# A change to a kernel

A Trainium2 kernel in raw Bass. Each change is traced through the code before it is run; then its result is given, and at the end why.

## The inputs

From the reference program:

~~~python
kernel_name = 'mk_lm_tower_d4_tok_ids256_r4_b9722d'
~~~

The reference program's inputs, by name, type and shape:

~~~text
x: int32 [4, 512]
mask_BSS_b0_1: bool [4, 512, 512]
fside_BSS_rel_dist: float32 [4, 512, 512]
L0_tok_atom_embed: float32 [100, 64]
L0_tok_neighbor_embed: float32 [100, 64]
L0_tok_w_rd: float32 [64]
L0_tok_w1: float32 [128, 64]
L0_tok_b1: float32 [64]
L0_tok_gamma: float32 [64]
L0_tok_beta: float32 [64]
L0_tok_w2: float32 [64, 64]
L0_tok_b2: float32 [64]
L0_attn_Wks: float32 [8, 64, 32]
L0_attn_Wqs: float32 [8, 64, 32]
L0_attn_Wvs: float32 [8, 64, 64]
L0_attn_Wo: float32 [8, 64, 64]
L0_ffn_gate_w: float32 [64, 16]
L0_ffn_gate_b: float32 [16]
L0_ffn_w1: float32 [16, 64, 128]
L0_ffn_b1: float32 [16, 128]
L0_ffn_w2: float32 [16, 128, 64]
L0_ffn_b2: float32 [16, 64]
L0_ffn_gamma: float32 [64]
L0_ffn_beta: float32 [64]
L1_attn_Wq: float32 [64, 64]
L1_attn_Wk: float32 [64, 64]
L1_attn_Wv: float32 [64, 64]
L1_ffn_W_gat: float32 [64, 16]
L1_ffn_att_src: float32 [4, 4]
L1_ffn_att_dst: float32 [4, 4]
L1_ffn_b_gat: float32 [16]
L1_ffn_ln_gamma: float32 [16]
L1_ffn_ln_beta: float32 [16]
L1_ffn_W1: float32 [4, 64, 128]
L1_ffn_b1: float32 [4, 128]
L1_ffn_W2: float32 [4, 128, 64]
L1_ffn_b2: float32 [4, 64]
L1_ffn_edge_index: int32 [2, 262144]
L2_attn_W_qkv: float32 [192, 64]
L2_attn_b_qkv: float32 [192]
L2_attn_kln_w: float32 [16, 1, 4]
L2_attn_kln_b: float32 [16, 1, 4]
L2_attn_vln_w: float32 [16, 1, 4]
L2_attn_vln_b: float32 [16, 1, 4]
L2_attn_W_proj: float32 [64, 64]
L2_attn_b_proj: float32 [64]
L2_ffn_router_w: float32 [8, 64]
L2_ffn_w1: float32 [8, 64, 64]
L2_ffn_b1: float32 [8, 64]
L2_ffn_w2: float32 [8, 64, 64]
L2_ffn_b2: float32 [8, 64]
L3_attn_Q: float32 [8, 32, 64]
L3_attn_K: float32 [8, 32, 64]
L3_attn_VO: float32 [8, 64, 64]
L3_ffn_ln1_w: float32 [64]
L3_ffn_ln2_w: float32 [64]
L3_ffn_wq: float32 [64, 64]
L3_ffn_wk: float32 [32, 64]
L3_ffn_wv: float32 [32, 64]
L3_ffn_wo: float32 [64, 64]
L3_ffn_router_w: float32 [8, 64]
L3_ffn_w1: float32 [8, 170, 64]
L3_ffn_w2: float32 [8, 64, 170]
L3_ffn_w3: float32 [8, 170, 64]
~~~

## The kernel

This version passes the check below. Parts that the changes do not touch are left out, as marked.

~~~python
from contextlib import ExitStack, nullcontext
import numpy as np
import concourse.bass as bass
from concourse import mybir
F32 = mybir.dt.float32
BF16 = mybir.dt.bfloat16
I32 = mybir.dt.int32
F8 = mybir.dt.float8e5
U8 = mybir.dt.uint8
U32 = mybir.dt.uint32
ALU = mybir.AluOpType
ACT = mybir.ActivationFunctionType
AX = mybir.AxisListType
P = 128
B, S, D = 4, 512, 64
NT = B * S // P
TB = S // P
N = B * S
# ... lines 19 to 25 left out
        self.sem = ctx.enter_context(nc.semaphore(name))
        self.count = 0
def bc(ap, axis, n):
    shape = list(ap.shape)
    shape.insert(axis, n)
    return ap.unsqueeze(axis).to_broadcast(shape)
# ... lines 32 to 69 left out
def _program(nc, T, out, ctx):
# ... lines 71 to 73 left out
    PS = ctx.enter_context(nc.psum_tensor("PS", [P, 8, 512], F32))
    PSh = PS[:].rearrange("p b n -> p (b n)").bitcast(BF16).rearrange("p (b n) -> p b n", b=8)
    H = sb("H", [P, NT, D])
    X = sb("X", [P, NT, D])
    XT2 = sb("XT2", [P, N])
    XT = XT2[0:D, :]
# ... lines 80 to 83 left out
    C, a = {}, 0
    for n, w in CONSTS.items():
        C[n] = Cc[:, a:a + w]
        a += w
    W = {}
# ... lines 89 to 108 left out
    def part(at, shape, dt=F32, rows=P):
        words = int(np.prod(shape)) * (1 if dt == U8 else 4) // 4
        v = arena[0:rows, at:at + words]
        if dt != F32:
            v = v.bitcast(dt)
        names = "abcdef"[:len(shape)]
        if len(shape) > 1:
            v = v.rearrange(f"p ({' '.join(names)}) -> p {' '.join(names)}", **{n: k for n, k in zip(names, shape)})
        return v
    identh = sb("identh", [P, P], BF16)
# ... lines 119 to 154 left out
    def softmax_attention(nh, G, batch, project, vo_src, vo_of, values, dst, scale, entered, ones=1.0, causal=False, rope=None, after=None, weights=None):
# ... lines 156 to 191 left out
        bank = lambda u: 2 * (number[u] % 3)
# ... lines 193 to 215 left out
        queries = lambda c: slice(c * P, S) if causal else slice(0, S)
        rr = lambda h: slice(h * hr, (h + 1) * hr)
        half = lambda j: slice(j * D, (j + 1) * D)
        with nc.Block() as block:
            @block.tensor
            def _(eng):
# ... lines 222 to 307 left out
                def unread(n, a=6):
                    for _ in range(n):
                        nc.tensor.matmul(PS[:, a, :], identh[:], bc(identh[:], 1, TB), start=True, stop=True, skip_group_check=True)
# ... lines 311 to 375 left out
                    nc.scalar.copy(MT[:, g % 2, :], PSh[:, bank(("T", g, 0)), 0:S]).then_inc(max_ready.sem, 1)
# ... lines 377 to 572 left out
    def linked_attentions(first, second, entered, after, block, before, weights, rope, masks, crossing):
# ... lines 574 to 620 left out
        bank = lambda u: 2 * (number[u] % 3)
# ... lines 622 to 650 left out
        queries = lambda g, c: slice(c * P, S) if late(g) else slice(0, S)
        rr = lambda h: slice(h * hr, (h + 1) * hr)
        half = lambda j: slice(j * D, (j + 1) * D)
        with nullcontext():
            @block.tensor
            def _(eng):
# ... lines 657 to 757 left out
                def unread(n, a=6):
                    for _ in range(n):
                        nc.tensor.matmul(PS[:, a, :], identh[:], bc(identh[:], 1, TB), start=True, stop=True, skip_group_check=True)
# ... lines 761 to 832 left out
                    nc.scalar.copy(MT[:, g % 2, :], PSh[:, bank(("T", g, 0)), 0:S]).then_inc(max_ready.sem, 1)
# ... lines 834 to 1036 left out
    turned = Signal(ctx, nc, "keys_turned")
# ... lines 1038 to 1043 left out
    def linear_attention(G, batch, project, vo_src, vo_of, values, dst, eps):
# ... lines 1045 to 1062 left out
        bank = lambda u: 2 * (number[u] % 3)
# ... lines 1064 to 1067 left out
        half = lambda j: slice(j * D, (j + 1) * D)
# ... lines 1069 to 1079 left out
        with nc.Block() as block:
# ... lines 1081 to 1085 left out
            def _(eng):
# ... lines 1087 to 1139 left out
                def unread(n, a):
                    for _ in range(n):
                        nc.tensor.matmul(PS[:, a, :], identh[:], bc(identh[:], 1, TB), start=True, stop=True, skip_group_check=True)
# ... lines 1143 to 1294 left out
    def experts(E, T, w1, w2, act_fn, gate, base, dst, b1, b2, aside=None, block=None, entered=None, between=None, after=None, keeps_turn=False):
# ... lines 1296 to 1304 left out
        half = lambda n: slice((n % 2) * D, (n % 2 + 1) * D)
        ends = lambda k: 0 <= k < PAIRS and tiles[2 * k + 1][1] == T - 1
        with nullcontext(block) as block:
# ... lines 1308 to 1401 left out
            def _(eng):
                v = nc.vector
                for k in range(PAIRS + 2 * LAG):
                    if ends(k - 2 * LAG):
                        b = tiles[2 * (k - 2 * LAG)][0]
                        y = slice(b * TB, (b + 1) * TB)
                        turned = PS[:, out_banks(b)[1], :].rearrange("p (t m d) -> p t m d", m=2, d=D)
# ... lines 1409 to 1447 left out
    def experts_by_gated_inputs(w1, w3, w2, pick, base, dst, entered):
# ... lines 1449 to 1456 left out
        half = lambda n: slice((n % 2) * D, (n % 2 + 1) * D)
# ... lines 1458 to 1466 left out
        with nullcontext():
# ... lines 1468 to 1546 left out
            def _(eng):
                for j in range(U + 1):
# ... lines 1549 to 1559 left out
                    if j >= 1 and steps[j - 1][1] == SPB - 1:
# ... lines 1561 to 1564 left out
                        nc.scalar.copy(OT[:, b % 2, :], PS[:, out_banks(b)[0], :]).then_inc(out_copied.sem, 1)
            @block.vector
            def _(eng):
                def gate_inputs(m):
# ... lines 1569 to 1572 left out
                    nc.vector.tensor_tensor(XG[:, m % 4, :], XT2[:, b * S:(b + 1) * S], PS[:, 4, :], ALU.mult).then_inc(inputs_gated.sem, 1)
                for m in items(0):
                    gate_inputs(m)
                for j in range(U + 2):
# ... lines 1577 to 1593 left out
                    if 2 <= j <= U + 1 and steps[j - 2][1] == SPB - 1:
                        b = steps[j - 2][0]
                        y = slice(b * TB, (b + 1) * TB)
                        turned = PS[:, out_banks(b)[1], :].rearrange("p (t m d) -> p t m d", m=2, d=D)
                        eng.wait_ge(turned_done.sem, t0 + b + 1)
                        nc.vector.tensor_tensor(dst[:, y, :], turned[:, :, 0], base[:, y, :], ALU.add).then_inc(half_added.sem, 1)
                        eng.wait_ge(half_added.sem, f0 + b + 1)
                        nc.vector.tensor_tensor(dst[:, y, :], turned[:, :, 1], dst[:, y, :], ALU.add).then_inc(out_added.sem, 1)
# ... lines 1602 to 1661 left out
    ET = sb("ET", [D, N])
    Y = sb("Y", [P, NT, D])
    R = sb("R", [P, NT, D])
    KVm = sb("KVm", [D, B, D])
# ... lines 1666 to 1668 left out
    row = lambda n: W["r_" + n][:]
    NF = XT
    EPP = EDGES // P
# ... lines 1672 to 1744 left out
    def opening():
        with nc.Block() as block:
# ... lines 1747 to 1759 left out
            def _(eng):
                v = nc.gpsimd
                eng.wait_ge(first_in.sem, 16 * (2 + len(FIRST)))
                v.tensor_copy(identh[:], ident).then_inc(made.sem, 1)
                v.tensor_scalar(notident[:], ident, -1.0, 1.0, ALU.mult, ALU.add).then_inc(made.sem, 1)
                v.tensor_copy(pickh[:], C["pick"]).then_inc(made.sem, 1)
                v.tensor_copy(causalh[:], C["causal"]).then_inc(made.sem, 1)
# ... lines 1767 to 1779 left out
                v.tensor_copy(pairsh[:].rearrange("p (e d) -> p e d", d=D), bc(C["pick"], 2, D)).then_inc(made.sem, 1)
# ... lines 1781 to 1783 left out
            def _(eng):
# ... lines 1785 to 1811 left out
                def joined(c):
                    tiles = slice(c * 8, (c + 1) * 8)
                    eng.wait_ge(joint_done.sem, c + 1)
                    v.tensor_tensor(Y[:, tiles, :], PS[:, 4 + c, :].rearrange("p (t n) -> p t n", n=D), bc(row("tok_b1"), 1, 8), ALU.add).then_inc(joint_out.sem, 1)
                def tokens(c):
                    tiles = slice(c * 8, (c + 1) * 8)
                    eng.wait_ge(token_done.sem, c + 1)
                    v.tensor_tensor(H[:, tiles, :], PS[:, 4 + c, :].rearrange("p (t n) -> p t n", n=D), bc(row("tok_b2"), 1, 8), ALU.add).then_inc(token_out.sem, 1)
# ... lines 1820 to 1825 left out
                v.tensor_scalar(OH[:], ids[:], C["col"][0:ATOMS], None, ALU.is_equal).then_inc(ids_hot.sem, 1)
# ... lines 1827 to 1847 left out
                v.reduce_sum(st[:, 0, :], Y[:], axis=AX.X).then_inc(spread_out.sem, 1)
# ... lines 1849 to 1852 left out
                v.tensor_tensor(tA[:], Y[:], bc(st[:, 1, :], 2, D), ALU.subtract).then_inc(spread_out.sem, 1)
# ... lines 1854 to 1866 left out
                v.tensor_tensor(X[:], X[:], bc(row("tok_gamma"), 1, NT), ALU.mult).then_inc(spread_out.sem, 1)
                eng.wait_ge(spread_out.sem, 9)
                v.tensor_tensor(X[:], X[:], bc(row("tok_beta"), 1, NT), ALU.add).then_inc(spread_out.sem, 1)
# ... lines 1870 to 1953 left out
            def _(eng):
# ... lines 1955 to 1957 left out
                for c in range(4):
                    eng.wait_ge(embedded.sem, c + 1)
                    nc.scalar.copy(ET[:, c * S:(c + 1) * S], PS[0:D, c, :]).then_inc(embed_out.sem, 1)
                for c in range(2):
                    eng.wait_ge(near_done.sem, c + 1)
                    nc.scalar.copy(NB[:, c * 8:(c + 1) * 8, :], PS[:, 4 + c, :].rearrange("p (t n) -> p t n", n=D)).then_inc(near_out.sem, 1)
                eng.wait_ge(keyed.sem, 5)
                def bins_out(m):
                    eng.wait_ge(binned.sem, 2 * m + 2)
                    for e in range(4):
                        own = slice(32 * e, 32 * e + 32)
                        nc.scalar.copy(counted_sets[own, 4 * m:4 * m + 4], PS[own, 6 + m % 2, :].rearrange("p (g n) -> p g n", n=P)[:, :, own]).then_inc(binned_out.sem, 1)
                for b in range(B):
                    eng.wait_ge(near_summed.sem, b + 1)
                    nc.scalar.activation(NF[:, b * S:(b + 1) * S], PS[0:D, b, :], ACT.Identity, bias=0.0, scale=w("w_rd")).then_inc(near_copied.sem, 1)
# ... lines 1973 to 1980 left out
                for c in range(4):
                    eng.wait_ge(lit_turned.sem, c + 1)
                    nc.scalar.copy(XT[:, c * S:(c + 1) * S], PS[0:D, c, :]).then_inc(lit_copied.sem, 1)
# ... lines 1984 to 1991 left out
    norm_steps = [Signal(ctx, nc, "norm_steps_q%d" % q) for q in range(4)]
# ... lines 1993 to 2001 left out
    turned_copied = Signal(ctx, nc, "turned_copied")
# ... lines 2003 to 2007 left out
    class Norm:
        def __init__(self, src, dst, eps=LN_EPS, center=True, gamma=None, beta=None, plus=None):
            self.src, self.dst, self.eps, self.center, self.gamma, self.beta, self.plus = src, dst, eps, center, gamma, beta, plus
            self.done = (5 if center else 3) + (gamma is not None) + (beta is not None)
            self.steps = self.done + (plus is not None)
    class Entering:
# ... lines 2014 to 2026 left out
        def begin(self, eng, q, i):
            if self.begins[i]:
                eng.wait_ge(norm_steps[q].sem, self.base[q] + self.begins[i])
            return self.norms[i], self.base[q] + self.begins[i], slice(q * TB, (q + 1) * TB)
        def sums(self, eng, q, i):
# ... lines 2032 to 2034 left out
            nc.vector.reduce_sum(st[:, 0, tq], m.src[:, tq], axis=AX.X).then_inc(norm_steps[q].sem, 1)
            eng.wait_ge(norm_steps[q].sem, n + 1)
            nc.vector.tensor_scalar(st[:, 1, tq], st[:, 0, tq], -1.0 / D, None, ALU.mult).then_inc(norm_steps[q].sem, 1)
        def centre(self, eng, q, i):
            m, n, tq = self.begin(eng, q, i)
            x = m.src[:, tq]
            if m.center:
                x = tA[:, tq]
                eng.wait_ge(norm_steps[q].sem, n + 2)
                nc.gpsimd.tensor_tensor(x, m.src[:, tq], bc(st[:, 1, tq], 2, D), ALU.add).then_inc(norm_steps[q].sem, 1)
                n += 3
                eng.wait_ge(norm_steps[q].sem, n)
            nc.gpsimd.tensor_tensor(tB[:, tq], x, x, ALU.mult).then_inc(norm_steps[q].sem, 1)
        def root(self, eng, q, i):
            m, n, tq = self.begin(eng, q, i)
            n += 4 if m.center else 1
            eng.wait_ge(norm_steps[q].sem, n)
            nc.vector.reduce_sum(st[:, 2, tq], tB[:, tq], axis=AX.X).then_inc(norm_steps[q].sem, 1)
            eng.wait_ge(norm_steps[q].sem, n + 1)
            nc.vector.tensor_scalar(st[:, 2, tq], st[:, 2, tq], 1.0 / D, m.eps, ALU.mult, ALU.add).then_inc(norm_steps[q].sem, 1)
        def apply(self, eng, q, i):
# ... lines 2056 to 2058 left out
            eng.wait_ge(norm_steps[q].sem, n)
            v.tensor_tensor(st[:, 3, tq], st[:, 2, tq], C["power"], ALU.pow).then_inc(norm_steps[q].sem, 1)
            n += 1
            eng.wait_ge(norm_steps[q].sem, n)
            v.tensor_tensor(m.dst[:, tq], tA[:, tq] if m.center else m.src[:, tq], bc(st[:, 3, tq], 2, D), ALU.mult).then_inc(norm_steps[q].sem, 1)
            for by, op in ((m.gamma, ALU.mult), (m.beta, ALU.add)):
                if by is not None:
                    n += 1
                    eng.wait_ge(norm_steps[q].sem, n)
                    v.tensor_tensor(m.dst[:, tq], m.dst[:, tq], bc(by, 1, TB), op).then_inc(norm_steps[q].sem, 1)
            if m.plus is not None:
                eng.wait_ge(norm_steps[q].sem, n + 1)
                to, l, r = m.plus
                v.tensor_tensor(to[:, tq], l[:, tq], r[:, tq], ALU.add).then_inc(norm_steps[q].sem, 1)
        def normed(self, eng, q):
            eng.wait_ge(norm_steps[q].sem, self.base[q] + self.ready)
# ... lines 2075 to 2083 left out
        def turned_out(self, eng, q, a):
            eng.wait_ge(tiles_turned.sem, self.t0 + q + 1)
            nc.scalar.copy(XT2[:, q * S:(q + 1) * S], PS[:, a, :]).then_inc(turned_copied.sem, 1)
    def entry(norms=(), turned=None, proj=(), gates=None, products=None, scales=(), late=False, aside=None, block=None, then=None, beside=None, early=None):
        quarter = lambda q: slice(q * TB, (q + 1) * TB)
# ... lines 2089 to 2100 left out
        bank = lambda j, h: 4 + 2 * (h if single else j)
        column = lambda t: t % 8 // 2 if single else t // 2
        with (nc.Block() if block is None else nullcontext(block)) as block:
# ... lines 2104 to 2112 left out
            def _(eng):
# ... lines 2114 to 2141 left out
                def projection(h):
                    eng.wait_ge(quarter_projected.sem, q0 + (2 * h + 2 if single else 4))
                    for j, (_, width, dst, bias) in enumerate(proj):
# ... lines 2145 to 2149 left out
                        else:
                            v.tensor_tensor(d, p, bc(bc(bias, 1, 2), 1, 4), ALU.add).then_inc(projection_out.sem, 1)
# ... lines 2152 to 2174 left out
                half = lambda h: slice(8 * h, 8 * h + 8)
                count = list(gv)
# ... lines 2177 to 2234 left out
                        when[h]["both"] = did(h, v.tensor_tensor(g, g, m, ALU.add))
# ... lines 2236 to 2240 left out
                        when[h]["both"] = did(h, v.tensor_tensor(g, g, term((i - 8) // 2), ALU.subtract))
# ... lines 2242 to 2257 left out
            def _(eng):
                if norms:
                    nc.scalar.activation(idle[:, 0:1], C["eps"][:, 0:1], ACT.Sqrt).then_inc(table_set.sem, 1)
                for k in range(NS + 3):
                    for q in reversed(range(4)):
# ... lines 2263 to 2267 left out
                        if i == energy:
                            if m.center or n:
                                eng.wait_ge(norm_steps[q].sem, nv[q] + first[n] + i)
                            nc.scalar.activation(tB[:, tq], tA[:, tq] if m.center else m.src[:, tq], ACT.Square).then_inc(norm_roots[q].sem, 1)
                        if i == energy + 1:
                            eng.wait_ge(norm_steps[q].sem, nv[q] + first[n] + i)
                            nc.scalar.activation(st[:, 3, tq], st[:, 2, tq], ACT.Sqrt, bias=C["eps"][:, 0:1] if m.eps == LN_EPS else C["eps"][:, 1:2], scale=1.0 / D).then_inc(norm_roots[q].sem, 1)
                if products is not None:
                    eng.wait_ge(products_done.sem, p0 + 1)
                    nc.scalar.copy(products[1][:, 0:len(products[0]) * D], PS[0:D, 7, 0:len(products[0]) * D]).then_inc(products_copied.sem, 1)
                if gates is not None:
                    nc.scalar.activation(idle[:, 1:2], C["eps"][:, 0:1], ACT.Exp).then_inc(table_set.sem, 1)
                if turned is not None:
                    for q in range(4):
                        eng.wait_ge(tiles_turned.sem, t0 + q + 1)
                        nc.scalar.copy(turned[:, q * S:(q + 1) * S], PS[0:rows, q, :]).then_inc(turned_copied.sem, 1)
# ... lines 2284 to 2292 left out
                def gates_out():
                    for q in (0, 2):
                        eng.wait_ge(quarter_gates.sem, y0 + q + 1)
                        nc.scalar.copy(GT2[:, q * S:(q + 1) * S], PS[:, 4 + q, :]).then_inc(gates_copied.sem, 1)
                then["gates_out"] = gates_out
            @block.tensor
            def _(eng):
                def turn(q):
                    eng.wait_ge(norm_steps[q].sem, nv[q] + ready)
# ... lines 2302 to 2305 left out
                def project(q):
                    eng.wait_ge(turned_copied.sem, x0 + q + 1)
# ... lines 2308 to 2324 left out
                for k in range(1, ready):
                    eng.wait_ge(norm_steps[0].sem, nv[0] + k)
# ... lines 2327 to 2334 left out
                if turned is not None:
                    eng.wait_ge(turned_copied.sem, x0 + 4)
# ... lines 2337 to 2340 left out
                def turn_gates():
                    for k in (20, 14, 8):
                        eng.wait_ge(gate_steps[0].sem, gate_steps[0].count - k)
                        dense(2)
                    for h in range(2):
                        eng.wait_ge(gate_steps[h].sem, gate_steps[h].count)
# ... lines 2347 to 2362 left out
        entry([Norm(H, X)], turned=XT2[:], products=([(w("a0_wvT")[:, h * D:(h + 1) * D], w("a0_wo")[:, h * D:(h + 1) * D]) for h in range(8)], MV, None))
# ... lines 2364 to 2437 left out
    def graph_nodes(block):
# ... lines 2439 to 2459 left out
        def _(eng):
            v = nc.vector
            src, rest = anode[:, 1].rearrange("p t v -> p v t"), R[:, :, 32:36].rearrange("p t v -> p v t")
            v.tensor_tensor(R[:, :, 0:16], hn[:], bc(row("g_att_dst"), 1, NT), ALU.mult).then_inc(nodes_done.sem, 1)
            v.tensor_tensor(R[:, :, 16:32], hn[:], bc(row("g_att_src"), 1, NT), ALU.mult).then_inc(nodes_done.sem, 1)
# ... lines 2465 to 2486 left out
    def peaks_find(eng, turned, n, signal, k):
        v = nc.vector
        eng.wait_ge(turned.sem, n)
# ... lines 2490 to 2497 left out
        eng = n[1]
# ... lines 2499 to 2508 left out
    VS, PS_, AS = 22, 3, 4
    VFIRST, PFIRST = 3, 2
    def graph_zeros(eng):
# ... lines 2512 to 2514 left out
        for a, n, k in ((0, HV, 0), (16 * HV, 4, 1)):
            v.tensor_scalar(away[:, a:a + 16 * n].rearrange("p (v h) -> p v h", h=16), bc(C["own"][:, 16 * k:16 * k + 16], 1, n), NEG, None, ALU.mult).then_inc(zeros_made.sem, 1)
# ... lines 2517 to 2558 left out
    def graph_rest(block):
        count = lambda eng: (eng.value_load(trips[0:1, 0:1], min_val=0, max_val=EPP), eng)
# ... lines 2561 to 2592 left out
        def _(eng):
            def f(i):
                eng.wait_ge(g_tensor.sem, PFIRST + i * PS_ + 1)
                nc.scalar.copy(masksT[:, 0], PSh[:, 5, C4 * P:(C4 + 1) * P]).then_inc(g_scalar.sem, 1)
                nc.scalar.copy(OHsT[:, 0], PSh[:, 5, 0:C4 * P].rearrange("p (c n) -> p c n", n=P)).then_inc(g_scalar.sem, 1)
                nc.scalar.copy(OHdT[:, 0], PS[:, 6, :].rearrange("p (c n) -> p c n", n=P)).then_inc(g_scalar.sem, 1)
# ... lines 2599 to 2610 left out
        def _(eng):
            v = nc.vector
            n = count(eng)
            def draw(r):
# ... lines 2615 to 2623 left out
                v.tensor_copy(R[:, 0, 56:64], spare[:]).then_inc(drawn.sem, 1)
# ... lines 2625 to 2627 left out
            def f(i):
                met = lambda k: eng.wait_ge(g_vector.sem, VFIRST + i * VS + k)
# ... lines 2630 to 2648 left out
                v.tensor_tensor(hatt, x[:, :, 0:HV], bc(row("g_att_src"), 1, C4), ALU.mult).then_inc(g_vector.sem, 1)
# ... lines 2650 to 2665 left out
    def graph_end(block):
        own, alone = R[:, :, 0:16], R[:, :, 16:32]
        heads = lambda x: x.rearrange("p t (h e) -> p t h e", e=4)
# ... lines 2669 to 2680 left out
        def _(eng):
# ... lines 2682 to 2712 left out
            def unread(n):
                for _ in range(n):
                    nc.tensor.matmul(PS[:, 3, :], identh[:], bc(identh[:], 1, TB), start=True, stop=True, skip_group_check=True)
# ... lines 2716 to 2736 left out
        def _(eng):
# ... lines 2738 to 2744 left out
            nc.gpsimd.tensor_tensor(alone, feats, bc(row("g_ln_gamma"), 1, NT), ALU.mult).then_inc(features_scaled.sem, 1)
        @block.scalar
        def _(eng):
            for t in range(STEPS):
                eng.wait_ge(hots_turned.sem, t + 1)
                nc.scalar.copy(masksT[:, t % 2], PSh[:, 5, C4 * P:(C4 + 1) * P]).then_inc(hots_copied.sem, 1)
                nc.scalar.copy(OHsT[:, t % 2], PSh[:, 5, 0:C4 * P].rearrange("p (c n) -> p c n", n=P)).then_inc(hots_copied.sem, 1)
                nc.scalar.copy(OHdT[:, t % 2], PS[:, 6, :].rearrange("p (c n) -> p c n", n=P)).then_inc(hots_copied.sem, 1)
# ... lines 2753 to 2760 left out
            nc.scalar.activation(idle[:, 0:1], C["eps"][:, 0:1], ACT.Sqrt).then_inc(table_set.sem, 1)
            eng.wait_ge(feature_steps.sem, 9)
            nc.scalar.activation(st[:, 2, :], s1, ACT.Sqrt, bias=C["eps"][:, 0:1], scale=1.0 / 16).then_inc(feature_root.sem, 1)
        @block.vector
        def _(eng):
# ... lines 2766 to 2867 left out
            v.tensor_tensor(feats, last(slice(0, HV)), own, ALU.add).then_inc(feature_steps.sem, 1)
            v.tensor_tensor(extra, last(slice(HV, SV)), extra, ALU.add).then_inc(feature_steps.sem, 1)
# ... lines 2870 to 2887 left out
        table_set.count += 1
    def l1_ffn():
        entry([Norm(H, X)], turned=XT2[:], proj=[(w("g_w"), 16, hn, None)], aside=graph_zeros, beside=first_edges, early=(early_trips, made_trips))
        with nc.Block() as block:
            graph_nodes(block)
            graph_rest(block)
            graph_end(block)
        then = {}
        with nc.Block() as block:
            entry(gates=(4, None), block=block, then=then)
            experts(4, 4, lambda e: w("f1_w1")[:, e // 2 * P:(e // 2 + 1) * P], lambda e: w("f1_w2")[:, e * D:(e + 1) * D],
                    ACT.Gelu, one_gate, H, H, b1=lambda e: w("f1_b1")[:, e:e + 1], b2=b2h[:, 1], block=block, entered=then)
    KVC = part(0, [NT, 2 * D])
    KVS = part(2048, [NT, 2 * D])
# ... lines 2902 to 2908 stand in the diff
    q_projected = Signal(ctx, nc, "q_projected")
    q_out = Signal(ctx, nc, "q_out")
    kv_steps = [Signal(ctx, nc, "kv_steps_q%d" % q) for q in range(B)]
    kv_roots = [Signal(ctx, nc, "kv_squares_and_roots_q%d" % q) for q in range(B)]
    kv_affine = [Signal(ctx, nc, "kv_gain_and_offset_q%d" % q) for q in range(B)]
    kv_met = Signal(ctx, nc, "kv_products_done")
    kv_masked = Signal(ctx, nc, "kv_products_masked")
    mix_done = Signal(ctx, nc, "mixing_weights_done")
    mix_out = Signal(ctx, nc, "mixing_weights_out")
    skip_added = Signal(ctx, nc, "skip_added")
    heads_mixed = Signal(ctx, nc, "heads_mixed")
# ... lines 2920 to 2925 stand in the diff
        def step(ins):
            ins.then_inc(kv_prepared.sem, 1)
            done[0] += 1
            eng.wait_ge(kv_prepared.sem, done[0])
        for x, names in ((wkv, (w("a2_wk"), w("a2_wv"))), (bkv, (row("a2_bk"), row("a2_bv")))):
            for k, name in enumerate(names):
                step(v.tensor_copy(x[:, k * D:(k + 1) * D], name))
            four = x.rearrange("p (g d) -> p g d", d=4)
            step(v.tensor_tensor(quads[:, 0], four[:, :, 0], four[:, :, 1], ALU.add))
            step(v.tensor_tensor(quads[:, 1], four[:, :, 2], four[:, :, 3], ALU.add))
            step(v.tensor_tensor(quads[:, 0], quads[:, 0], quads[:, 1], ALU.add))
            step(v.tensor_scalar(quads[:, 0], quads[:, 0], 0.25, None, ALU.mult))
            step(v.tensor_tensor(four, four, bc(quads[:, 0], 2, 4), ALU.subtract))
        for x, names in ((gkv, ("a2_kln_w", "a2_vln_w")), (tkv, ("a2_kln_b", "a2_vln_b"))):
# ... lines 2940 to 3041 stand in the diff
                    eng.wait_ge(kv_steps[q].sem, LAST)
                    nc.gpsimd.tensor_tensor(z, z, bc(gkv, 1, TB), ALU.mult).then_inc(kv_affine[q].sem, 1)
                    eng.wait_ge(kv_affine[q].sem, 1)
                    nc.gpsimd.tensor_tensor(z, z, bc(tkv, 1, TB), ALU.add).then_inc(kv_affine[q].sem, 1)
                for q in range(B - 1):
                    eng.wait_ge(lit_heads.sem, q + 1)
                    nc.gpsimd.tensor_tensor(H[:, quarter(q)], H[:, quarter(q)], Y[:, quarter(q)], ALU.add).then_inc(l2_summed.sem, 1)
            @block.vector
            def _(eng):
                v = nc.vector
                def step(k, q):
# ... lines 3053 to 3059 stand in the diff
                        eng.wait_ge(kv_roots[q].sem, 1)
                        v.reduce_sum(chan[:, 0, tq], four(KVS, q), axis=AX.X).then_inc(own.sem, 1)
                    elif k == 2:
                        eng.wait_ge(kv_roots[q].sem, 2)
                        v.tensor_scalar(chan[:, 2, tq], chan[:, 1, tq], 1e-5, None, ALU.add).then_inc(own.sem, 1)
                    elif k == 3:
                        eng.wait_ge(own.sem, 3)
                        v.reciprocal(chan[:, 2, tq], chan[:, 2, tq]).then_inc(own.sem, 1)
                    else:
                        eng.wait_ge(own.sem, 4)
# ... lines 3070 to 3097 stand in the diff
    def l2_ffn(after, to_causal):
        then = {}
        with nc.Block() as block:
            entry([Norm(H, X, plus=(H, H, X))], turned=XT2[:], proj=[(w("f2_router"), 8, L16[:, :, 0:8], None)], gates=(8, None), block=block, then=then)
            experts(8, 4, lambda g: w("f2_w1")[:, g // 2 * P:(g // 2 + 1) * P], lambda g: w("f2_w2")[:, g * D:(g + 1) * D],
                    ACT.Gelu, lambda g, m: picked(2 * g + m, D), H, H, b1=lambda g: w("f2_b1")[:, g:g + 1], b2=b2h[:, 2], block=block, entered=then, after=after, keeps_turn=True)
            l3_attn(after, to_causal, block, then)
    def l3_attn(entered, after, block, ahead):
        def project(g, k, j):
            b, n = divmod(g, 2)
            return w("a3_wqk")[j * D:(j + 1) * D, n * P:(n + 1) * P], XT2[j * D:(j + 1) * D, b * S:(b + 1) * S]
        def project_pairs(g, k, j):
            return w("f3_w" + "qk"[k])[j * D:(j + 1) * D], XT2[j * D:(j + 1) * D, g * S:(g + 1) * S]
        linked_attentions(Heads(2 * B, project, w("a3_vo"), lambda g, p: 2 * (g % 2) + p, X, H, 1.0 / 8.0),
                          Heads(B, project_pairs, MV[:, 0:4 * D], lambda g, p: p, R, X, 0.25), entered, after, block, ahead,
                          weights={"pairs": [(w("f3_wv")[:, (h // 2) * D:(h // 2 + 1) * D], w("f3_wo")[:, h * D:(h + 1) * D]) for h in range(4)], "out": MV[:, 0:4 * D], "by": w("f3_ln1")[0:D],
                                   "scales": [(w("f3_wq"), w("f3_ln1")), (w("f3_wk"), w("f3_ln1"))]},
                          rope=(C["cos"], C["sin"]), masks=(causalh[:], C["lower"]), crossing=True)
    def l3_ffn():
        then = {}
        with nc.Block() as block:
            entry([Norm(X, R, eps=1e-6, center=False, gamma=row("f3_ln2"), plus=(Y, H, X))], turned=XT2[:],
# ... lines 3120 to 3136 left out
def laid_out(i):
# ... lines 3138 to 3141 left out
    o["ids"] = g("x").astype(np.int32).reshape(N)
    pairs = lambda a: np.ascontiguousarray(a.reshape(B, S, TB, P).transpose(3, 0, 2, 1).reshape(P, NT, S))
    o["rel"] = pairs(g("fside_BSS_rel_dist"))
    o["adj"] = pairs(g("mask_BSS_b0_1").view(np.uint8)).view(np.int32)
    ex = lambda a: a.transpose(1, 0, 2).reshape(a.shape[1], -1)
    over = lambda *a: np.concatenate(a if len(a) > 1 else a * 2, axis=0)
    thrice = lambda a: np.tile(np.pad(a, ((0, 16 - a.shape[0]), (0, 0))), (3, 1))
    halves = lambda a: ex(a.reshape(a.shape[0] // 2, 2 * D, -1))
    W = {}
    R = {}
    W["atom_embed"], W["neighbor_embed"] = g("L0_tok_atom_embed"), g("L0_tok_neighbor_embed")
    W["w_rd"] = g("L0_tok_w_rd")[:, None]
    W["tok_w1a"], W["tok_w1b"], W["tok_w2"] = g("L0_tok_w1")[:D], g("L0_tok_w1")[D:], g("L0_tok_w2")
    R["tok_b1"], R["tok_gamma"], R["tok_beta"], R["tok_b2"] = g("L0_tok_b1"), g("L0_tok_gamma"), g("L0_tok_beta"), g("L0_tok_b2")
    W["a0_wqk"], W["a0_wo"] = over(ex(g("L0_attn_Wqs")), ex(g("L0_attn_Wks"))), ex(g("L0_attn_Wo"))
    W["a0_wvT"] = ex(g("L0_attn_Wvs").transpose(0, 2, 1))
    W["f0_gate"], R["f0_gate_b"] = over(g("L0_ffn_gate_w")), g("L0_ffn_gate_b")
    W["f0_w1"], W["f0_w2"], W["f0_b1"], W["f0_b2"] = halves(g("L0_ffn_w1")), ex(g("L0_ffn_w2")), g("L0_ffn_b1").T, thrice(g("L0_ffn_b2"))
    R["f0_gamma"], R["f0_beta"] = g("L0_ffn_gamma"), g("L0_ffn_beta")
    W["a1_wq"], W["a1_wk"], W["a1_wv"] = over(g("L1_attn_Wq").T), over(g("L1_attn_Wk").T), g("L1_attn_Wv").T
    qkv = g("L2_attn_W_qkv").reshape(16, 3, 4, D)
# ... lines 3163 to 3173 stand in the diff
    W["f2_b1"] = g("L2_ffn_b1").reshape(4, P).T
    W["a3_wqk"] = over(*(g("L3_attn_" + n).transpose(2, 0, 1).reshape(D, -1) for n in "QK"))
    W["a3_vo"] = ex(g("L3_attn_VO"))
    HD = 16
    swap = np.r_[HD // 2:HD, 0:HD // 2]
    def rope_rows(w, heads, each):
        w = np.repeat(w.reshape(heads, HD, D), each, axis=0)
        z = np.zeros((2, 4, KD, D), np.float32)
        z[0, :, :HD], z[1, :, :HD] = w, w[:, swap]
        return over(z[0].reshape(P, D).T, z[1].reshape(P, D).T)
    W["f3_wq"], W["f3_wk"] = rope_rows(g("L3_ffn_wq"), 4, 1), rope_rows(g("L3_ffn_wk"), 2, 2)
    W["f3_wv"] = g("L3_ffn_wv").reshape(2, HD, D).transpose(1, 0, 2).reshape(HD, 2 * D)
    W["f3_wo"] = g("L3_ffn_wo").reshape(D, 4, HD).transpose(2, 1, 0).reshape(HD, 4 * D)
    W["f3_ln1"], R["f3_ln2"] = over(g("L3_ffn_ln1_w")[:, None]), g("L3_ffn_ln2_w")
    W["f3_router"] = over(g("L3_ffn_router_w").T)
# ... lines 3189 to 3195 left out
    W["g_w"] = over(g("L1_ffn_W_gat"))
    R["g_att_src"], R["g_att_dst"] = g("L1_ffn_att_src").reshape(16), g("L1_ffn_att_dst").reshape(16)
# ... lines 3198 to 3209 left out
    T = {n: nc.dram_tensor("in_" + n, list(a.shape), mybir.dt.from_np(a.dtype), kind="ExternalInput").ap() for n, a in arrays.items()}
# ... lines 3211 to 3214 left out
~~~

## The check

Each version is built for the chip and then run in the instruction-level simulator with its race detector on. The run must end, and the outputs must be finite and agree with the reference within bounds. A version can fail by a data race, a semaphore race, a deadlock, NaN or inf, wrong values, a read of memory that it has not written, or a refusal by the build. The simulator fills memory that was never written with NaN and refuses most reads of bytes that still belong to an earlier tile.

## Change 1, to the kernel above

~~~diff
--- before.py
+++ after.py
@@ -2902,7 +2902,8 @@
     wkv = part(4096, [2 * D])
     bkv, gkv, tkv = (part(4224 + 128 * k, [2 * D]) for k in range(3))
     quads = part(4608, [2, 32])
-    MB = part(4736, [B, D])[0:D]
+    MB = part(4736, [B, D])
+    QC = part(5120, [B, 2 * P])
     chan = sb("chan", [P, 3, NT, 32])
     kv_prepared = Signal(ctx, nc, "kv_weights_prepared")
     kv_projected = Signal(ctx, nc, "kv_projected")
@@ -2920,6 +2921,8 @@
     bias_added = Signal(ctx, nc, "bias_added")
     lit_heads = Signal(ctx, nc, "lit_heads")
     l2_summed = Signal(ctx, nc, "l2_summed")
+    KV_PREPARED = 18
+    MET_AT, MASK_AT, MIX_AT = (3, 2), (4, 2), (3, 3)
     def kv_weights(eng):
         v = nc.gpsimd
         done = [0]
@@ -2940,102 +2943,142 @@
             for k, name in enumerate(names):
                 step(v.tensor_copy(x[:, k * D:(k + 1) * D], row(name)))
     def l2_attn():
-        entry([Norm(H, X)], turned=XT2[:], aside=kv_weights)
         quarter = lambda q: slice(q * TB, (q + 1) * TB)
         four = lambda x, q: x[:, quarter(q)].rearrange("p t (g d) -> p t g d", d=4)
+        half = lambda r: slice(r * D, (r + 1) * D)
         SKEW, LAST = 2, 5
         schedule = [(k - SKEW * q, q) for k in range(LAST + SKEW * (B - 1)) for q in reversed(range(B)) if 0 <= k - SKEW * q < LAST]
         gained = lambda eng, q: eng.wait_ge(kv_affine[q].sem, 2)
+        MET, MIXING = 6, 7
+        kv_bank = lambda q: 2 * (q % (B - 1))
+        head_bank = lambda q: (2, 4, 0, 0)[q]
+        head_at = lambda q, c: (q == B - 1) * P + c * D
+        tiles_of = lambda q, r: [q * TB + 2 * c + r for c in range(2)]
         with nc.Block() as block:
+            entry([Norm(H, X)], turned=XT2[:], aside=kv_weights, block=block)
+            turned = turned_copied.count - B
+            normed = [norm_steps[q].count for q in range(B)]
             @block.tensor
             def _(eng):
                 def kv(q):
-                    for t in range(q * TB, (q + 1) * TB):
-                        r = slice((t % 2) * D, (t % 2 + 1) * D)
-                        c = t % TB // 2
-                        ins = nc.tensor.matmul(PS[:, 2 * q + t % 2, c * 2 * D:(c + 1) * 2 * D], XT2[r, t * P:(t + 1) * P], wkv[r], start=True, stop=True, skip_group_check=True)
+                    if q == 0:
+                        eng.wait_ge(kv_prepared.sem, KV_PREPARED)
+                    if q < 2:
+                        eng.wait_ge(turned_copied.sem, turned + 2 * q + 2)
+                    if q == B - 1:
+                        eng.wait_ge(kv_steps[0].sem, 1)
+                    for c in range(2):
+                        for r in range(2):
+                            t = tiles_of(q, r)[c]
+                            ins = nc.tensor.matmul(PS[:, kv_bank(q) + r, c * 2 * D:(c + 1) * 2 * D], XT2[half(r), t * P:(t + 1) * P], wkv[half(r)], start=True, stop=True, skip_group_check=True)
                     ins.then_inc(kv_projected.sem, 1)
+                def queries(q):
+                    for r in range(2):
+                        x = XT2[half(r), q * S:(q + 1) * S].rearrange("p (c r n) -> p c r n", r=2, n=P)[:, :, r]
+                        ins = nc.tensor.matmul(PS[half(r), 6 + q // 2, (q % 2) * 2 * P:(q % 2 + 1) * 2 * P], w("a2_wq")[half(r)], x, start=True, stop=True, skip_group_check=True)
+                    ins.then_inc(q_projected.sem, 1)
+                def skip(q):
+                    eng.wait_ge(kv_steps[min(q + 1, B - 1)].sem, 1)
+                    for c in range(2):
+                        for r in range(2):
+                            t = tiles_of(q, r)[c]
+                            a = head_at(q, c)
+                            nc.tensor.matmul(PS[:, head_bank(q) + r, a:a + D], XT2[half(r), t * P:(t + 1) * P], w("a2_wp")[half(r)], start=q < B - 1 and c == 0, stop=False, skip_group_check=True)
                 def met(q):
                     gained(eng, q)
+                    if q >= 1:
+                        eng.wait_ge(kv_masked.sem, q)
                     for t in range(q * TB, (q + 1) * TB):
-                        ins = nc.tensor.matmul(PS[0:D, 2 * q, 0:D], KVC[:, t, D:2 * D], KVC[:, t, 0:D], start=t % TB == 0, stop=t % TB == TB - 1)
+                        ins = nc.tensor.matmul(PS[0:D, MET, 0:D], KVC[:, t, D:2 * D], KVC[:, t, 0:D], start=t % TB == 0, stop=t % TB == TB - 1)
                     ins.then_inc(kv_met.sem, 1)
-                def skip(q):
-                    eng.wait_ge(kv_steps[q].sem, 1)
-                    for t in range(q * TB, (q + 1) * TB):
-                        c = t % TB
-                        nc.tensor.matmul(PS[:, 2 * q + 1, c * D:(c + 1) * D], XT[:, t * P:(t + 1) * P], w("a2_wp"), start=c == 0, stop=False, skip_group_check=True)
                 def mixing(q):
                     eng.wait_ge(kv_masked.sem, q + 1)
-                    nc.tensor.matmul(PS[0:D, 2 * q, D:2 * D], KVm[:, q, :], w("a2_wp"), start=True, stop=True, skip_group_check=True).then_inc(mix_done.sem, 1)
+                    eng.wait_ge(q_out.sem, 2)
+                    if q >= 1:
+                        eng.wait_ge(mix_out.sem, q)
+                    for r in range(2):
+                        ins = nc.tensor.matmul(PS[half(r), MIXING, 0:D], KVm[:, q, :], w("a2_wp")[0:D], start=True, stop=True, skip_group_check=True)
+                    ins.then_inc(mix_done.sem, 1)
                 def heads(q):
                     eng.wait_ge(mix_out.sem, q + 1)
-                    for t in range(q * TB, (q + 1) * TB):
-                        c = t % TB
-                        ins = nc.tensor.matmul(PS[:, 2 * q + 1, c * D:(c + 1) * D], ET[:, t * P:(t + 1) * P], MB[:, q, :], start=False, stop=True, skip_group_check=True)
+                    if q == B - 1:
+                        eng.wait_ge(bias_added.sem, q)
+                    for c in range(2):
+                        for r in range(2):
+                            a = head_at(q, c)
+                            ins = nc.tensor.matmul(PS[:, head_bank(q) + r, a:a + D], QC[half(r), q, c * P:(c + 1) * P], MB[half(r), q, :], start=False, stop=True, skip_group_check=True)
                     ins.then_inc(heads_mixed.sem, 1)
-                def unread(n, a=0):
+                def unread(n):
                     for _ in range(n):
-                        nc.tensor.matmul(PS[:, a, :], identh[:], bc(identh[:], 1, TB), start=True, stop=True, skip_group_check=True)
-                kv(0)
-                kv(1)
+                        nc.tensor.matmul(PS[:, MET, :], identh[:], bc(identh[:], 1, TB), start=True, stop=True, skip_group_check=True)
+                for q in range(B - 1):
+                    kv(q)
                 for q in range(B):
-                    nc.tensor.matmul(PS[0:D, 4 + q, :], w("a2_wq")[0:D], XT[:, q * S:(q + 1) * S], start=True, stop=True).then_inc(q_projected.sem, 1)
-                for q in (2, 3):
-                    eng.wait_ge(q_out.sem, 2 * (q - 1))
-                    kv(q)
-                for n, (k, q) in enumerate(schedule[:schedule.index((1, B - 1)) + 1]):
-                    if n % 2:
-                        eng.wait_ge(kv_steps[q].sem, k + 1)
+                    queries(q)
+                kv(B - 1)
+                skip(0)
+                for k, q in schedule[schedule.index((2, 0)):]:
+                    if k == 0:
+                        skip(q - 1)
+                        if q == B - 1:
+                            skip(q)
+                        continue
+                    if (k, q) == (2, 0):
+                        eng.wait_ge(q_out.sem, 1)
+                    eng.wait_ge(kv_steps[q].sem, k + 1)
+                    if (k, q) == MET_AT:
+                        met(0)
+                    elif (k, q) == MIX_AT:
+                        mixing(0)
                         unread(1)
-                    if k == 1:
-                        skip(q)
-                met(0)
-                mixing(0)
-                heads(0)
-                eng.wait_ge(kv_affine[1].sem, 1)
-                unread(1, 6)
-                met(1)
+                        met(1)
+                        heads(0)
+                    elif schedule.index((k, q)) < schedule.index(MET_AT):
+                        unread(2)
                 mixing(1)
+                unread(2)
+                met(2)
                 heads(1)
-                eng.wait_ge(kv_affine[2].sem, 1)
-                unread(1, 6)
-                met(2)
+                mixing(2)
+                unread(1)
                 met(3)
-                mixing(2)
+                heads(2)
                 mixing(3)
-                heads(2)
+                unread(1)
                 heads(3)
             @block.scalar
             def _(eng):
-                def q_copy(q):
-                    eng.wait_ge(q_projected.sem, q + 1)
-                    nc.scalar.activation(ET[:, q * S:(q + 1) * S], PS[0:D, 4 + q, :], ACT.Identity, bias=w("a2_bq"), scale=1.0).then_inc(q_out.sem, 1)
+                def q_copy(i):
+                    eng.wait_ge(q_projected.sem, 2 * i + 2)
+                    nc.scalar.activation(QC[:, 2 * i:2 * i + 2].rearrange("p q n -> p (q n)"), PS[:, 6 + i, :], ACT.Identity, bias=w("a2_bq"), scale=1.0).then_inc(q_out.sem, 1)
                 for n, (k, q) in enumerate(schedule):
                     if k == 1:
                         eng.wait_ge(kv_steps[q].sem, 1)
                         nc.scalar.activation(KVS[:, quarter(q)], KVC[:, quarter(q)], ACT.Square).then_inc(kv_roots[q].sem, 1)
+                        if q in (1, 2):
+                            q_copy(q - 1)
                     if k == 2:
                         eng.wait_ge(kv_steps[q].sem, 2)
                         nc.scalar.activation(chan[:, 1, quarter(q)], chan[:, 0, quarter(q)], ACT.Sqrt, scale=1.0 / 3.0).then_inc(kv_roots[q].sem, 1)
-                    if k == 2 and q < 2:
-                        q_copy(2 * q)
-                        q_copy(2 * q + 1)
                 nc.scalar.activation(idle[:, 0:1], C["eps"][:, 0:1], ACT.Gelu).then_inc(table_set.sem, 1)
                 def mixing_out(q):
                     eng.wait_ge(mix_done.sem, q + 1)
-                    nc.scalar.copy(MB[:, q, :], PS[0:D, 2 * q, D:2 * D]).then_inc(mix_out.sem, 1)
+                    nc.scalar.copy(MB[:, q, :], PS[:, MIXING, 0:D]).then_inc(mix_out.sem, 1)
                 def gelu(q):
                     eng.wait_ge(bias_added.sem, q + 1)
                     nc.scalar.activation(Y[:, quarter(q)], Y[:, quarter(q)], ACT.Gelu).then_inc(lit_heads.sem, 1)
                 mixing_out(0)
+                mixing_out(1)
                 gelu(0)
-                for q in range(1, B):
-                    mixing_out(q)
-                for q in range(1, B):
-                    gelu(q)
+                mixing_out(2)
+                gelu(1)
+                mixing_out(3)
+                gelu(2)
+                gelu(3)
             @block.gpsimd
             def _(eng):
+                for q in range(B):
+                    eng.wait_ge(norm_steps[q].sem, normed[q])
                 nc.gpsimd.tensor_tensor(H[:], H[:], X[:], ALU.add).then_inc(skip_added.sem, 1)
                 for q in range(B - 1):
                     z = KVC[:, quarter(q)]
@@ -3053,7 +3096,7 @@
                     own, tq = kv_steps[q], quarter(q)
                     if k == 0:
                         eng.wait_ge(kv_projected.sem, q + 1)
-                        p = PS[:, 2 * q:2 * q + 2, 0:4 * D].rearrange("p r (t n) -> p t r n", n=2 * D)
+                        p = PS[:, kv_bank(q):kv_bank(q) + 2, 0:4 * D].rearrange("p r (t n) -> p t r n", n=2 * D)
                         v.tensor_tensor(KVC[:, tq].rearrange("p (t r) n -> p t r n", r=2), p, bc(bc(bkv, 1, 2), 1, 2), ALU.add).then_inc(own.sem, 1)
                         return
                     if k == 1:
@@ -3070,28 +3113,32 @@
                         v.tensor_tensor(four(KVC, q), four(KVC, q), bc(chan[:, 2, tq], 3, 4), ALU.mult).then_inc(own.sem, 1)
                 def masked_(q):
                     eng.wait_ge(kv_met.sem, q + 1)
-                    v.tensor_tensor(KVm[:, q, :], PS[0:D, 2 * q, 0:D], C["heads"][0:D], ALU.mult).then_inc(kv_masked.sem, 1)
+                    v.tensor_tensor(KVm[:, q, :], PS[0:D, MET, 0:D], C["heads"][0:D], ALU.mult).then_inc(kv_masked.sem, 1)
                 def biased(q):
                     eng.wait_ge(heads_mixed.sem, q + 1)
-                    v.tensor_tensor(Y[:, quarter(q)], PS[:, 2 * q + 1, 0:TB * D].rearrange("p (t n) -> p t n", n=D), bc(row("a2_bp"), 1, TB), ALU.add).then_inc(bias_added.sem, 1)
+                    p = PS[:, head_bank(q):head_bank(q) + 2, head_at(q, 0):head_at(q, 2)].rearrange("p r (t n) -> p t r n", n=D)
+                    y = Y[:, quarter(q)].rearrange("p (t r) n -> p t r n", r=2)
+                    v.tensor_tensor(y, p, bc(bc(row("a2_bp"), 1, 2), 1, 2), ALU.add).then_inc(bias_added.sem, 1)
                 def summed_(q):
                     eng.wait_ge(lit_heads.sem, q + 1)
                     v.tensor_tensor(H[:, quarter(q)], H[:, quarter(q)], Y[:, quarter(q)], ALU.add).then_inc(l2_summed.sem, 1)
                 for k, q in schedule:
                     step(k, q)
-                    if (k, q) == (3, B - 1):
+                    if (k, q) == MASK_AT:
                         masked_(0)
-                biased(0)
                 q = B - 1
                 z = KVC[:, quarter(q)]
                 eng.wait_ge(kv_steps[q].sem, LAST)
                 v.tensor_tensor(z, z, bc(gkv, 1, TB), ALU.mult).then_inc(kv_affine[q].sem, 1)
+                masked_(1)
                 eng.wait_ge(kv_affine[q].sem, 1)
                 v.tensor_tensor(z, z, bc(tkv, 1, TB), ALU.add).then_inc(kv_affine[q].sem, 1)
-                for q in range(1, B):
-                    masked_(q)
-                for q in range(1, B):
-                    biased(q)
+                biased(0)
+                masked_(2)
+                biased(1)
+                masked_(3)
+                biased(2)
+                biased(3)
                 eng.wait_ge(skip_added.sem, 1)
                 summed_(B - 1)
         table_set.count += 1
@@ -3163,11 +3210,11 @@
     bq = g("L2_attn_b_qkv").reshape(16, 3, 4)
     for n, k in (("q", 0), ("k", 1), ("v", 2)):
         W["a2_w" + n] = over(qkv[:, k].reshape(D, D).T)
-    W["a2_bq"] = bq[:, 0].reshape(D, 1)
+    W["a2_bq"] = over(bq[:, 0].reshape(D, 1))
     R["a2_bk"], R["a2_bv"] = bq[:, 1].reshape(D), bq[:, 2].reshape(D)
     for n in ("kln_w", "kln_b", "vln_w", "vln_b"):
         R["a2_" + n] = g("L2_attn_" + n).reshape(D)
-    W["a2_wp"], R["a2_bp"] = g("L2_attn_W_proj").T, g("L2_attn_b_proj")
+    W["a2_wp"], R["a2_bp"] = over(g("L2_attn_W_proj").T), g("L2_attn_b_proj")
     W["f2_router"] = over(g("L2_ffn_router_w").T)
     W["f2_w1"], W["f2_b2"] = halves(g("L2_ffn_w1").reshape(4, 2, D, D).transpose(0, 2, 1, 3).reshape(4, D, 2 * D)), thrice(g("L2_ffn_b2"))
     W["f2_w2"] = g("L2_ffn_w2").reshape(4, P, D).transpose(1, 0, 2).reshape(P, 4 * D)
~~~

### Trace

1. Hunks in order.
 (a) `MB` grows to 128 rows, and `QC = part(5120, [B, 2 * P])` is new in the arena.
 (b) The constants `KV_PREPARED = 18`, `MET_AT`, `MASK_AT` and `MIX_AT` are added.
 (c) `entry` moves into the attention's block. `kv_bank`, `head_bank` and `head_at` are new, `MET` is bank 6 and `MIXING` is bank 7.
 (d) Tensor: `kv`, `queries`, `skip`, `met`, `mixing`, `heads`, `unread` and their order are rewritten.
 (e) Scalar: two `q_copy` calls of 512 columns, and `mixing_out` and `gelu` interleaved.
 (f) Gpsimd: waits on `norm_steps` come before the sum into `H`.
 (g) Vector: new PSUM views and a new order of `masked_` and `biased`.
 (h) `a2_bq` and `a2_wp` are doubled to 128 rows.

2. Arena. `KVC` takes words 0-2047 and `KVS` 2048-4095. `wkv` is 4096-4223, the three vectors end at 4608, and `quads` ends at 4672. `MB` is 4736-4991 and `QC` is 5120-6143. These do not overlap. The arena's full size is in left-out lines.

3. Does 18 match the steps of `kv_weights`? Each of two `x` does two copies and five quad steps, which gives 14. The gain and offset pairs add four copies, which gives 18. `kv(0)` waits for all of them before it reads `wkv`. Vector reads `bkv` only after `kv_projected`, so it is ordered behind the same wait. The removed block boundary is replaced here.

4. The other orders the boundary gave. Entry's scalar copies banks 0..3 to `XT2` in order of q.
 - `kv(0)` waits `turned + 2`, so tiles 0-3 are there and banks 0,1 are read out.
 - `kv(1)` waits `turned + 4`, which frees banks 2,3.
 - `kv(2)` writes banks 4,5 and its tiles are already covered.
 - Entry's tensor stream also prints `eng.wait_ge(turned_copied.sem, x0 + 4)`, but this call passes no `gates` and the stream returns before it.
 - Gpsimd overwrites `H` only after `norm_steps[q]` reaches `normed[q]` for all q. The last norm step follows the reads of `H`, and `X` is complete by then.
 The updates of the `.count` fields stand in left-out lines, as does entry's handling of `then=None` with a given block.

5. Schedule by hand: (0,0) (1,0) (0,1) (2,0) (1,1) (3,0) (0,2) (2,1) (4,0) (1,2) (3,1) (0,3) (2,2) (4,1) (1,3) (3,2) (2,3) (4,2) (3,3) (4,3). Tensor issues kv 0-2, four queries, then `kv(3)` behind `kv_steps[0] >= 1`. That wait is Vector's read of banks 0,1, exactly what kv(3) overwrites. `skip(0)` into banks 2,3 waits `kv_steps[1] >= 1`, `skip(1)` into 4,5 waits `kv_steps[2]`, and `skip(2)` and `skip(3)` into 0,1 wait `kv_steps[3]`. Every reuse of a kv bank has its reader's increment.

6. Could `unread` destroy queries in bank 6? At (2,0) tensor waits `q_out >= 1`. Scalar issues `q_copy(0)` at (1,1), after `q_projected` reaches 2. Scalar meets (2,0) first, needing `kv_steps[0] >= 2`, and Vector gets there from scalar's own (1,0). No cycle forms. `q_copy(1)` reads bank 7 at (1,2), and `mixing` waits `q_out >= 2`.

7. Queries layout. `x` views 512 columns as (c r n) and picks r, so tiles 2c+r land at columns (q%2)*256 + c*128 of rows `half(r)`. `q_copy(i)` moves the whole bank into `QC[:, 2i:2i+2]`, and `heads` reads `QC[half(r), q, c*P:(c+1)*P]`. This agrees with `tiles_of`. The bias needs 128 rows and `over(bq...)` gives them.

8. The two queries halves use different row tiles and one bank. Is that a collision? Their outputs are partitions 0-63 and 64-127. The Trainium skill's PSUM page reports the collision for different row tiles on one bank × quadrant, while a vendor sentence there is stricter and speaks of the bank. The quadrants here are disjoint, so the measured condition is not met; a small doubt stays. `kv`, `skip` and `heads` put r in separate banks. `mixing` uses row tile 0 for both halves.

9. Written bits. `skip(q)` for q<3 starts at c=0 in each of the two banks and clears the whole bank; c=1 has no start and overwrites where the bits are clear. `skip(3)` uses columns 128-255 of banks 0,1 with no start. `kv(3)` had set bits there, but `skip(2)` with start came directly before and cleared them, so it overwrites. `heads` then adds. No later start touches banks 0-5, so both groups survive, as the skill's PSUM page allows for disjoint columns.

10. The tail, traced for deadlock and bank sharing.
 - At (3,2) `met(0)` needs `kv_affine[0] >= 2`, from gpsimd after (4,0).
 - Vector does `masked_(0)` after (4,2), when met(0) is already issued.
 - At (3,3) `mixing(0)` needs `kv_masked >= 1`, so the following `unread` and `met(1)` in bank 6 are safe. `heads(0)` waits `mix_out >= 1`, which scalar gives after its schedule.
 - Vector: gain on q=3, `masked_(1)`, offset, `biased(0)`, `masked_(2)`. Tensor: `mixing(1)` at `kv_masked >= 2`, `met(2)`, `heads(1)` at `mix_out >= 2`. Scalar has done `mixing_out(1)` before `gelu(0)`.
 - `mixing(2)` needs `kv_masked` 3; `met(3)` needs Vector's own second `kv_affine[3]`, already issued. `heads(2)` needs `mix_out` 3, behind `gelu(0)`, which needs `biased(0)`.
 - `mixing(3)` needs `masked_(3)`, behind `biased(1)`, behind `heads(1)`. `heads(3)` needs `mix_out` 4, behind `gelu(1)`, and `bias_added >= 3`.
 Every wait is met by earlier work.

11. Is bank 0/1 read by `biased(2)` while tensor writes it? Between heads(2) and heads(3) tensor writes only banks 7 and 6, and `heads(3)` waits `bias_added >= 3`. Bank 7 is rewritten only at `mix_out >= q`. The dummy in bank 6 always follows the `kv_masked` wait of the mixing before it.

12. `MB` is filled from `PS[:, MIXING, 0:D]`, both halves written by the two `mixing` matmuls. `KVm` has 64 rows and meets `w("a2_wp")[0:D]`; `skip` uses `[half(r)]`, valid with `over`. `biased` reads [P, 2, 2, D] and writes `Y` in the order (t r), which matches tile 2c+r. At most one PSUM input is present.

13. `idle[:, 0:1]` is written by scalar in entry and again here, now in one block. Scalar's queue is strict FIFO and many waits fed by scalar's own results lie between, so the writes are ordered.

14. Weighing: no fault found. The riskiest new access is `skip(3)` and `heads(3)` sharing banks 0,1 with quarter 2. It is closed by `start=q < B - 1 and c == 0` and by `eng.wait_ge(bias_added.sem, q)`. What doubt is left concerns the queries' row tiles in one bank and entry's unseen lines. The forecast is a pass.

Verdict before the run: it passes the check (chance of passing: 77 in 100).

### Result

The version passed the check. It also gave the right result on a Trainium2 chip.

## Why change 1 passed

A near version failed with a data race:

~~~text
PsumBankConflict: PSUM bank conflict (core 0): PE WRITE(PS) and the earlier DVE READ(PS) both use PSUM bank 0, partitions 0-31, and nothing orders them: the earlier instruction is DVE instruction #991 and engine PE is only synchronized with DVE instructions through #990.
Prior Instruction I-7367 : DVE TensorTensor wait:S[kv_projected]>=1 out=[dt.float32@arena_set:[[16384, 128], [1, 512]]] in=[dt.float32@PS_set:[[4096, 128], [128, 2], [512, 2], [1, 128]], dt.float32@arena_set+4224:[[16384, 128], [0, 2], [0, 2], [1, 128]]] op=AluOpType.add  update:S[kv_steps_q0]++1
[cut]
~~~

From that version to this one (the hunks that bear on the fault; 5 others are left out):

~~~diff
--- before.py
+++ after.py
@@ -2950,7 +2950,8 @@
         schedule = [(k - SKEW * q, q) for k in range(LAST + SKEW * (B - 1)) for q in reversed(range(B)) if 0 <= k - SKEW * q < LAST]
         gained = lambda eng, q: eng.wait_ge(kv_affine[q].sem, 2)
-        query_bank = lambda q, r: 2 * ((q + 2) % B) + r
-        head_bank = lambda q, r: 2 * (q // 2) + r
-        head_at = lambda q, c: (q % 2) * P + c * D
+        MET, MIXING = 6, 7
+        kv_bank = lambda q: 2 * (q % (B - 1))
+        head_bank = lambda q: (2, 4, 0, 0)[q]
+        head_at = lambda q, c: (q == B - 1) * P + c * D
         tiles_of = lambda q, r: [q * TB + 2 * c + r for c in range(2)]
         with nc.Block() as block:
@@ -2965,63 +2966,74 @@
                     if q < 2:
                         eng.wait_ge(turned_copied.sem, turned + 2 * q + 2)
+                    if q == B - 1:
+                        eng.wait_ge(kv_steps[0].sem, 1)
                     for c in range(2):
                         for r in range(2):
                             t = tiles_of(q, r)[c]
-                            ins = nc.tensor.matmul(PS[:, 2 * q + r, c * 2 * D:(c + 1) * 2 * D], XT2[half(r), t * P:(t + 1) * P], wkv[half(r)], start=True, stop=True, skip_group_check=True)
+                            ins = nc.tensor.matmul(PS[:, kv_bank(q) + r, c * 2 * D:(c + 1) * 2 * D], XT2[half(r), t * P:(t + 1) * P], wkv[half(r)], start=True, stop=True, skip_group_check=True)
                     ins.then_inc(kv_projected.sem, 1)
                 def queries(q):
                     for r in range(2):
                         x = XT2[half(r), q * S:(q + 1) * S].rearrange("p (c r n) -> p c r n", r=2, n=P)[:, :, r]
-                        ins = nc.tensor.matmul(PS[half(r), query_bank(q, r), 2 * P:4 * P], w("a2_wq")[half(r)], x, start=True, stop=True, skip_group_check=True)
+                        ins = nc.tensor.matmul(PS[half(r), 6 + q // 2, (q % 2) * 2 * P:(q % 2 + 1) * 2 * P], w("a2_wq")[half(r)], x, start=True, stop=True, skip_group_check=True)
                     ins.then_inc(q_projected.sem, 1)
                 def skip(q):
-                    if q % 2 == 0:
-                        eng.wait_ge(kv_steps[q // 2].sem, 1)
+                    eng.wait_ge(kv_steps[min(q + 1, B - 1)].sem, 1)
                     for c in range(2):
                         for r in range(2):
                             t = tiles_of(q, r)[c]
                             a = head_at(q, c)
-                            nc.tensor.matmul(PS[:, head_bank(q, r), a:a + D], XT2[half(r), t * P:(t + 1) * P], w("a2_wp")[half(r)], start=q % 2 == 0 and c == 0, stop=False, skip_group_check=True)
+                            nc.tensor.matmul(PS[:, head_bank(q) + r, a:a + D], XT2[half(r), t * P:(t + 1) * P], w("a2_wp")[half(r)], start=q < B - 1 and c == 0, stop=False, skip_group_check=True)
                 def met(q):
-                    if q % 2 == 0:
-                        eng.wait_ge(kv_steps[2 + q // 2].sem, 1)
                     gained(eng, q)
+                    if q >= 1:
+                        eng.wait_ge(kv_masked.sem, q)
                     for t in range(q * TB, (q + 1) * TB):
-                        ins = nc.tensor.matmul(PS[0:D, 4 + q, 0:D], KVC[:, t, D:2 * D], KVC[:, t, 0:D], start=t % TB == 0, stop=t % TB == TB - 1)
+                        ins = nc.tensor.matmul(PS[0:D, MET, 0:D], KVC[:, t, D:2 * D], KVC[:, t, 0:D], start=t % TB == 0, stop=t % TB == TB - 1)
                     ins.then_inc(kv_met.sem, 1)
                 def mixing(q):
                     eng.wait_ge(kv_masked.sem, q + 1)
+                    eng.wait_ge(q_out.sem, 2)
+                    if q >= 1:
+                        eng.wait_ge(mix_out.sem, q)
                     for r in range(2):
-                        ins = nc.tensor.matmul(PS[half(r), 4 + q, D:2 * D], KVm[:, q, :], w("a2_wp")[0:D], start=True, stop=True, skip_group_check=True)
+                        ins = nc.tensor.matmul(PS[half(r), MIXING, 0:D], KVm[:, q, :], w("a2_wp")[0:D], start=True, stop=True, skip_group_check=True)
                     ins.then_inc(mix_done.sem, 1)
                 def heads(q):
-                    eng.wait_ge(q_out.sem, 2 * q + 2)
                     eng.wait_ge(mix_out.sem, q + 1)
+                    if q == B - 1:
+                        eng.wait_ge(bias_added.sem, q)
                     for c in range(2):
                         for r in range(2):
                             a = head_at(q, c)
-                            ins = nc.tensor.matmul(PS[:, head_bank(q, r), a:a + D], QC[half(r), q, c * P:(c + 1) * P], MB[half(r), q, :], start=False, stop=True, skip_group_check=True)
+                            ins = nc.tensor.matmul(PS[:, head_bank(q) + r, a:a + D], QC[half(r), q, c * P:(c + 1) * P], MB[half(r), q, :], start=False, stop=True, skip_group_check=True)
                     ins.then_inc(heads_mixed.sem, 1)
                 def unread(n):
                     for _ in range(n):
-                        nc.tensor.matmul(PS[:, query_bank(0, 0), 2 * P:4 * P], identh[:], bc(identh[:], 1, 2), start=True, stop=True, skip_group_check=True)
-                for q in range(B):
+                        nc.tensor.matmul(PS[:, MET, :], identh[:], bc(identh[:], 1, TB), start=True, stop=True, skip_group_check=True)
+                for q in range(B - 1):
                     kv(q)
                 for q in range(B):
                     queries(q)
+                kv(B - 1)
                 skip(0)
-                skip(1)
-                skip(2)
-                skip(3)
-                eng.wait_ge(q_out.sem, 1)
-                for n, (k, q) in enumerate(schedule[schedule.index((2, 1)):]):
+                for k, q in schedule[schedule.index((2, 0)):]:
+                    if k == 0:
+                        skip(q - 1)
+                        if q == B - 1:
+                            skip(q)
+                        continue
+                    if (k, q) == (2, 0):
+                        eng.wait_ge(q_out.sem, 1)
                     eng.wait_ge(kv_steps[q].sem, k + 1)
-                    unread(UNREAD)
                     if (k, q) == MET_AT:
                         met(0)
-                    if (k, q) == MIX_AT:
+                    elif (k, q) == MIX_AT:
                         mixing(0)
+                        unread(1)
                         met(1)
                         heads(0)
+                    elif schedule.index((k, q)) < schedule.index(MET_AT):
+                        unread(2)
                 mixing(1)
                 unread(2)
~~~

The easiest place to break was PSUM banks 0 and 1, which Vector still reads for quarter 0 when tensor has more projections to write. Here `queries` writes `PS[half(r), 6 + q // 2, ...]`, so banks 6 and 7, and the first write to return to bank 0 is `kv(B - 1)`, behind `if q == B - 1: eng.wait_ge(kv_steps[0].sem, 1)`. That increment comes from the very read the message prints: `wait:S[kv_projected]>=1`, `update:S[kv_steps_q0]++1`.

The near version had `query_bank = lambda q, r: 2 * ((q + 2) % B) + r`, which gives bank 0 for q = 2, r = 0. Its queries ran straight after the kv loop with no `kv_steps` wait; the first such wait stood in `skip(0)`. The message does not name the PE write, but in the printed lines `queries(2)` is the only write to bank 0 between `kv(0)` and that wait. Vector reads columns 0-255 and the query writes `2 * P:4 * P`, columns 256-511. The message states the rule: same bank, same partitions, nothing orders them. The PSUM skill page agrees: disjoint columns of one bank × quadrant still collide. The near version's effect on a chip is not run.

The trace in hindsight. The forecast was right. Step 5 decided it: it matched each reused kv bank to the increment of its Vector read.

Step 11 is false in "always follows the kv_masked wait of the mixing before it": ten `unread(2)` calls come before `MET_AT` with no mixing before them, guarded by `eng.wait_ge(q_out.sem, 1)`. Step 10's "when met(0) is already issued" is false as an order: Vector may arrive first and is held by `eng.wait_ge(kv_met.sem, q + 1)`.

The result settles the doubt of step 8 for this kernel, since simulator and chip both passed. The arena size of step 2 and entry's handling in step 4 rested on left-out lines; the message's stride of 16384 words covers `QC`, which ends at 6144.

To carry over. When projections are moved onto PSUM banks that another engine is still reading, compute the bank of every write and find the wait that shows that read complete before the first write, even where the columns are disjoint.
